# Decoder layer with top-k self-attention, gating, cross-attention and fused linear block

A Trainium2 kernel in raw Bass, and a series of changes to it. Each change is traced through the code, then its result is given.

The kernel runs a decoder layer over B batches, with one hand-written instruction stream per engine and counting semaphores between them; `at(batch, per_batch, n)` turns a batch and a step into a semaphore count. The compute engines run `body(0, True, False)`, a loop over the middle batches, `body(B - 1, False, True)` and a tail, and one `body(i)` interleaves the self-attention of batch `i` with the rest of batch `i - 1` and the front of batch `i + 1`. The tensor engine writes scores to `score_ps`, transposes to the two `T` banks and products to the two `A` banks. The scalar engine copies or exponentiates them into SBUF, the vector engine keeps the top 64 of 256 scores, normalises, mixes with the gate and takes statistics, and Pool does squares, norms and layernorms. The buffers `attnT`, `gate_e` and `y` are single, so each part of them must be read for one batch before the next batch overwrites it.

## The inputs

The reference program's inputs, by name, type and shape:

~~~text
x: float32 [32, 256, 512]
ctx_512: float32 [32, 256, 256]
L0_attn_Wq: float32 [512, 512]
L0_attn_bq: float32 [512]
L0_attn_Wk: float32 [512, 512]
L0_attn_bk: float32 [512]
L0_attn_Wv: float32 [512, 512]
L0_attn_bv: float32 [512]
L0_attn_Wo: float32 [512, 512]
L0_attn_bo: float32 [512]
L0_attn_Wt: float32 [512, 1]
L0_attn_bt: float32 [1]
L0_attn_Wg: float32 [512, 512]
L0_attn_bg: float32 [512]
L0_xattn_Wq: float32 [512, 512]
L0_xattn_bq: float32 [512]
L0_xattn_Wk: float32 [256, 512]
L0_xattn_bk: float32 [512]
L0_xattn_Wv: float32 [256, 512]
L0_xattn_bv: float32 [512]
L0_ffn_W: float32 [32, 512, 512]
L0_ffn_b: float32 [32, 512]
L0_ffn_ids: int32 [8]
L0_ffn_weights: float32 [8]
~~~

## The kernel

This version passes the check below. Parts that the changes do not touch are left out, as marked.

~~~python
from contextlib import ExitStack
import concourse.bass as bass
from concourse import mybir
P = 128
ALU = mybir.AluOpType
ACT = mybir.ActivationFunctionType
AX = mybir.AxisListType
F32 = mybir.dt.float32
BF16 = mybir.dt.bfloat16
I32 = mybir.dt.int32
KEEP_SHARE = 4
STRUCK = -1e30
LN_EPS = 1e-5
NORM_FLOOR = 1e-12
BQ, BK, BV, BG, BO, BVX, BF = range(7)
def at(batch, per_batch, n):
    return batch * per_batch + n
class Steps:
    def __init__(self, engine, sem):
        self.engine, self.sem, self.n = engine, sem, 0
    def mark(self, instruction):
        instruction.then_inc(self.sem, 1)
        self.n += 1
        return self.n
    def wait(self, n):
        self.engine.wait_ge(self.sem, n)
    def restart(self):
        if self.n:
            self.engine.wait_ge(self.sem, self.n)
            self.engine.sem_clear(self.sem)
        self.n = 0
def decoder_layer(nc, x, ctx, aWq, abq, aWk, abk, aWv, abv, aWo, abo, aWt, abt, aWg, abg,
                  xWq, xbq, xWk, xbk, xWv, xbv, fW, fb, fids, fweights, out):
    B, S, D = x.shape
    C = ctx.shape[2]
    H, DH = 16, D // 16
    NT = S // P
    KD, KC = D // P, C // P
    HQ = P // DH
    NQ = NT * (H // HQ)
    G = H // HQ
    ROUNDS = S // KEEP_SHARE // 8
    NW = fids.shape[0]
    assert NT == 2 and KD == 4 and KC == 2 and NQ == 8 and S == 256
    stack = ExitStack()
    with stack:
        def sb(name, shape, dt=F32):
            return stack.enter_context(nc.sbuf_tensor(name, shape, dt))
        def sem(name):
            return stack.enter_context(nc.semaphore(name))
        w_q, w_k, w_v, w_g, w_o = (sb(n, [P, KD, D]) for n in ("w_q", "w_k", "w_v", "w_g", "w_o"))
        w_a = sb("w_a", [P, KD, C])
        w_vx = sb("w_vx", [P, KC, D])
# ... lines 54 to 70 left out
        x_res = sb("x_res", [P, NT, D])
        xT = sb("xT", [P, KD, S])
        qk = sb("qk", [P, NT, 2 * D])
        sq = sb("sq", [P, NT, 2 * D])
# ... lines 75 to 116 left out
        score_ps = stack.enter_context(nc.psum_tensor("score_ps", [P, 2, HQ, S], F32))
        T = [stack.enter_context(nc.psum_tensor(f"turn_ps{i}", [P, 512], F32)) for i in range(2)]
        A = [stack.enter_context(nc.psum_tensor(f"acc_ps{i}", [P, 512], F32)) for i in range(2)]
# ... lines 120 to 139 left out
        s_v_f = sem("v_product")
        s_g_f = sem("gate_product")
        s_pt_f = sem("probs_turned")
        s_pv_f = sem("attn_product")
        s_o_f = sem("out_product")
        s_x1t_f = sem("x1_turned")
        s_a_f = sem("a_product")
# ... lines 147 to 166 left out
        s_pt = sem("probsT_ready")
        s_at = sem("attnT_ready")
        s_v = sem("v_copied")
        s_g = sem("gate_exp_ready")
        s_mix = sem("out_taken")
        s_y1 = sem("stats1_ready")
# ... lines 173 to 180 left out
        s_pc = sem("pcT_ready")
        s_y2 = sem("cross_taken")
        s_y2s = sem("stats2_ready")
        s_x2 = sem("x2_ready")
        s_x2t = sem("x2T_ready")
        s_y3 = sem("ffn_taken")
        s_y3s = sem("stats3_ready")
        s_x3 = sem("x3_ready")
        s_out = sem("out_stored")
        s_dve = sem("vector_step")
        s_pool = sem("pool_step")
        s_seq = sem("wait_carriers")
        x_v = x.rearrange("b (t p) d -> b p t d", p=P)
        c_v = ctx.rearrange("b (t p) d -> b p t d", p=P)
        o_v = out.rearrange("b (t p) d -> b p t d", p=P)
        def of(view, b):
            if isinstance(b, int):
                return view[b]
            return view[bass.ds(b, 1)].rearrange("u p t d -> (u p) t d")
        block = stack.enter_context(nc.Block())
        @block.sync
        def _(sp):
            def load_x(b):
                if not isinstance(b, int) or b:
                    sp.wait_ge(s_xt_f, at(b, NT, 0))
                sp.dma_start(x_in[:], of(x_v, b)).then_inc(s_x, 16)
            def load_for_back(b):
                if not isinstance(b, int) or b:
                    sp.wait_ge(s_y1, at(b, NT, 0))
                    sp.wait_ge(s_pc_f, at(b, 1, 0))
                sp.dma_start(x_res[:], of(x_v, b)).then_inc(s_res, 16)
                sp.dma_start(c_sb[:], of(c_v, b)).then_inc(s_c, 16)
            def store(b):
                sp.wait_ge(s_x3, at(b, NT, NT))
                sp.dma_start(of(o_v, b), x3).then_inc(s_out, 16)
            def setup():
                sp.dma_start(x_in[:], of(x_v, 0)).then_inc(s_x, 16)
                sp.dma_start(ids_sb[:], fids.rearrange("(a k) -> a k", a=1)).then_inc(s_ids, 16)
                sp.dma_start(raw_wq, xWq.rearrange("(a p) n -> p a n", p=P)).then_inc(s_rawx, 16)
                sp.dma_start(raw_wk, xWk.rearrange("(a p) n -> p a n", p=P)).then_inc(s_rawx, 16)
                sp.dma_start(f_w_wide[:], fweights.partition_broadcast(P)).then_inc(s_small, 16)
                sp.dma_start(f_w_col[:], fweights.rearrange("(k a) -> k a", a=1)).then_inc(s_small, 16)
                for n, b in enumerate((abq, abk, abv, abg, abo, xbv)):
                    sp.dma_start(bias_f32[:, n], b.partition_broadcast(3)).then_inc(s_small, 16)
                with nc.allow_non_contiguous_dma(reason="three short vectors, once"):
                    sp.dma_start(wt_cols[:], aWt.rearrange("(a p) n -> p (a n)", p=P)).then_inc(s_small, 16)
                    sp.dma_start(bq_cols[:], xbq.rearrange("(a p) -> p a", p=P)).then_inc(s_small, 16)
                sp.dma_start(neg_bt[:], abt.partition_broadcast(P)).then_inc(s_small, 16)
                sp.wait_ge(s_ids, 16)
                fW_v = fW.rearrange("n (a p) d -> n p a d", p=P)
                ids = [sp.value_load(ids_sb[0:1, k:k + 1], min_val=0, max_val=fW.shape[0] - 1) for k in range(NW)]
                for k, n in enumerate(ids):
                    sp.dma_start(f_b_rows[k:k + 1], fb[bass.ds(n, 1)]).then_inc(s_small, 16)
                for k, n in enumerate(ids):
                    if k >= 2:
                        sp.wait_ge(s_fused, k - 1)
                    sp.dma_start(f_stage[k % 2].rearrange("p (a d) -> p a d", a=KD),
                                 fW_v[bass.ds(n, 1)].rearrange("u p a d -> (u p) a d"))\
                      .then_inc(s_fload[k % 2], 16)
            setup()
            load_for_back(0)
            load_x(1)
            with sp.Fori(1, B - 1) as i:
                load_x(i + 1)
                load_for_back(i)
                store(i - 1)
            load_for_back(B - 1)
            store(B - 2)
            store(B - 1)
            sp.wait_ge(s_out, 16 * B)
        @block.gpsimd
        def _(pool):
            step = Steps(pool, s_pool)
            def setup():
                for w, src in ((w_q, aWq), (w_k, aWk), (w_v, aWv), (w_g, aWg), (w_o, aWo), (w_vx, xWv)):
                    pool.dma_start(w[:], src.rearrange("(a p) n -> p a n", p=P)).then_inc(s_wload, 16)
                pool.memset(ident[:], 0.0).then_inc(s_const0, 1)
                pool.memset(ones[:], 1.0).then_inc(s_const, 1)
                pool.memset(ones_rows[:], 1.0).then_inc(s_const, 1)
                pool.memset(minus_half[:], -0.5).then_inc(s_const, 1)
                pool.memset(qT[:], 0.0).then_inc(s_const, 1)
                pool.wait_ge(s_const0, 1)
                pool.affine_select(out=ident[:], in_=ident[:], compare_op=ALU.not_equal, fill=1.0,
                                   base=0, pattern=[[-1, P]], channel_multiplier=1).then_inc(s_const, 1)
                pool.wait_ge(s_const, 5)
            def squares(b):
                for n in range(2 * NT):
                    t, half = divmod(n, 2)
                    part = slice(half * D, half * D + D)
                    pool.wait_ge(s_qk, at(b, 2 * NT, n + 1))
                    pool.tensor_tensor(sq[:, t, part], qk[:, t, part], qk[:, t, part], ALU.mult)\
                        .then_inc(s_sq, 1)
            def norms(b):
                pool.wait_ge(s_ss, at(b, 1, 1))
                pool.sem_inc(s_seq, 1)
                step.wait(step.mark(pool.tensor_scalar(sumsq[:], sumsq[:], NORM_FLOOR ** 2, None, ALU.max)))
                pool.tensor_tensor(inv_norm[:].rearrange("p t h -> p (t h)"), sumsq[:].rearrange("p t h -> p (t h)"),
                                   minus_half[:], ALU.pow).then_inc(s_in, 1)
                pool.wait_ge(s_tn, at(b, 1, 1))
                for t in range(NT):
                    v = qk[:, t].rearrange("p (h d) -> p h d", d=DH)
                    pool.tensor_tensor(v, v, inv_norm[:, t].unsqueeze(2).to_broadcast([P, 2 * H, DH]), ALU.mult)\
                        .then_inc(s_qn, 1)
            def layernorm(b, stats_sem, dst, dst_sem, src, store_wait=None):
# ... lines 285 to 292 left out
                for t in range(NT):
                    pool.tensor_scalar(dst[:, t], src[:, t], rstd[:, t:t + 1], shift[:, t:t + 1],
                                       ALU.mult, ALU.add).then_inc(dst_sem, 1)
            def body(i, first, last):
                step.restart()
                if not first:
                    layernorm(i - 1, s_y1, x1, s_x1, y)
                    layernorm(i - 1, s_y2s, x2, s_x2, y)
                    layernorm(i - 1, s_y3s, x3, s_x3, y, at(i - 1, 16, 0))
                if not last:
                    squares(i + 1)
                    norms(i + 1)
            setup()
            squares(0)
            norms(0)
            body(0, True, False)
            with pool.Fori(1, B - 1) as i:
                body(i, False, False)
            body(B - 1, False, True)
            step.restart()
            layernorm(B - 1, s_y1, x1, s_x1, y)
            layernorm(B - 1, s_y2s, x2, s_x2, y)
            layernorm(B - 1, s_y3s, x3, s_x3, y, 16 * (B - 1))
        @block.scalar
        def _(act):
            def setup():
                n = 0
                for et in range(KD):
                    n += 1
                    act.wait_ge(s_fill, n)
                    act.activation(wqT[:, et], T[n % 2][:], ACT.Copy).then_inc(s_empty, 1)
                for e2 in range(KD // 2):
                    n += 1
                    act.wait_ge(s_fill, n)
                    act.activation(wkT[:, 2 * e2:2 * e2 + 2], T[n % 2][:].rearrange("p (a c) -> p a c", a=2),
                                   ACT.Copy).then_inc(s_empty, 1)
                for dt in range(KD):
                    n += 1
                    act.wait_ge(s_fill, n)
                    act.activation(w_a[:, dt], A[dt % 2][:, 0:C], ACT.Copy).then_inc(s_empty, 1)
                n += 1
                act.wait_ge(s_fill, n)
                act.activation(b_a[:], A[0][:, 0:KC], ACT.Copy).then_inc(s_empty, 1)
                n += 1
                act.wait_ge(s_fill, n)
                act.activation(bias_f32[:, BF], A[1][0:3, :], ACT.Copy).then_inc(s_empty, 1)
                for dt in range(KD):
                    n += 1
                    act.wait_ge(s_fill, n)
                    act.activation(w_f[:, dt], T[n % 2][:], ACT.Copy).then_inc(s_empty, 1)
                act.wait_ge(s_small, 16 * (11 + NW))
                act.activation(neg_bt[:], neg_bt[:], ACT.Copy, scale=-1.0).then_inc(s_empty, 1)
                act.wait_ge(s_empty, n + 1)
            def front_x(b):
                for t in range(NT):
                    act.wait_ge(s_xt_f, at(b, NT, t + 1))
                    act.activation(xT[:, :, t * P:t * P + P], T[t][:].rearrange("p (a k) -> p a k", a=KD),
                                   ACT.Copy).then_inc(s_xt, 1)
            def front_qk(b):
# ... lines 352 to 362 left out
            def front_turn(b):
                for t in range(NT):
                    part = slice(t * P, t * P + P)
                    act.wait_ge(s_qkt_f, at(b, 2 * NT, 2 * t + 1))
                    for j in range(HQ):
                        rows = slice(j * DH, j * DH + DH)
                        last = act.activation(qT[rows, j, :, part], T[0][rows].rearrange("p (g k) -> p g k", g=G),
                                              ACT.Copy)
                    last.then_inc(s_qkt, 1)
                    act.wait_ge(s_qkt_f, at(b, 2 * NT, 2 * t + 2))
                    act.activation(kT[:, :, part], T[1][:].rearrange("p (g k) -> p g k", g=G), ACT.Copy)\
                       .then_inc(s_qkt, 1)
            def take_scores(b, s):
                act.wait_ge(s_sc_f, at(b, NQ, s + 1))
                if s >= 2:
                    act.wait_ge(s_pr, at(b, NQ, s - 1))
                elif not (isinstance(b, int) and b == 0):
                    act.wait_ge(s_pr, at(b - 1, NQ, NQ + s - 1))
                act.activation(scores[:, s % 2], score_ps[:, s % 2], ACT.Copy).then_inc(s_sc, 1)
                if s >= 4:
                    act.wait_ge(s_pt_f, at(b, 2 * NQ, 2 * (s - 3)))
                elif not (isinstance(b, int) and b == 0):
                    act.wait_ge(s_pt_f, at(b - 1, 2 * NQ, 2 * (NQ + s - 3)))
                act.activation(probs[:, s % 4], score_ps[:, s % 2], ACT.Exp).then_inc(s_ex, 1)
            def take_probs(b, s):
                for half in range(2):
                    act.wait_ge(s_pt_f, at(b, 2 * NQ, 2 * s + half + 1))
                    if half == 0 and s >= 2:
                        act.wait_ge(s_pv_f, at(b, NQ, s - 1))
                    act.activation(probsT[:, s % 2, 2 * half:2 * half + 2],
                                   T[half][:].rearrange("p (h k n) -> p h k n", h=2, k=NT), ACT.Copy)\
                       .then_inc(s_pt, 1)
            def values(b):
                for t in range(NT):
                    act.wait_ge(s_v_f, at(b, NT, t + 1))
                    act.activation(v_sb[:, t], A[1 - t][:], ACT.Copy).then_inc(s_v, 1)
            def gates(b):
                for t in range(NT):
                    act.wait_ge(s_g_f, at(b, NT, t + 1))
                    act.activation(gate_e[:, t], A[1 - t][:], ACT.Exp, scale=-1.0).then_inc(s_g, 1)
            def turn_tiles(b, filled, dst, ready):
                for t in range(NT):
                    act.wait_ge(filled, at(b, NT, t + 1))
                    act.activation(dst[:, :, t * P:t * P + P], T[t][:].rearrange("p (a k) -> p a k", a=KD),
                                   ACT.Copy).then_inc(ready, 1)
            def cross_front(b):
                turn_tiles(b, s_x1t_f, x1T, s_x1t)
                for c in range(KC):
                    act.wait_ge(s_a_f, at(b, KC, c + 1))
                    act.activation(aT[:, c], A[c][:, 0:S], ACT.Identity, bias=b_a[:, c:c + 1]).then_inc(s_a, 1)
                act.wait_ge(s_ct_f, at(b, 1, 1))
                act.activation(cT[:], T[0][:].rearrange("p (c k) -> p c k", c=KC), ACT.Copy).then_inc(s_ct, 1)
            def cross_exp(b):
                for t in range(NT):
                    act.wait_ge(s_mx, at(b, NT, t + 1))
                    act.activation(p2[:, t], A[1 - t][:, 0:S], ACT.Exp, bias=neg_max[:, t:t + 1],
                                   accum_out=x_sum[:, t:t + 1]).then_inc(s_p2, 1)
            def cross_back(b):
                act.wait_ge(s_p2t_f, at(b, 1, 1))
                act.activation(p2T[:], T[0][:].rearrange("p (t k n) -> p t k n", t=NT, k=NT), ACT.Copy)\
                   .then_inc(s_p2t, 1)
                act.wait_ge(s_pc_f, at(b, 1, 1))
                act.activation(pcT[:], A[1][:].rearrange("p (c k) -> p c k", c=KC), ACT.Copy).then_inc(s_pc, 1)
            def body(i, first, last):
                if not first:
                    take_probs(i - 1, NQ - 1)
                values(i)
                take_scores(i, 1)
                for s in range(1, NQ):
                    take_probs(i, s - 1)
                    if not first and s == 2:
                        cross_front(i - 1)
                        cross_exp(i - 1)
                    if not first and s == 3:
                        cross_back(i - 1)
                    if s == 3:
                        gates(i)
                    if not first and s == 4:
                        turn_tiles(i - 1, s_x2t_f, x2T, s_x2t)
                    if not last and s == 4:
                        front_x(i + 1)
                    if s < NQ - 1:
                        take_scores(i, s + 1)
                    if not last and s == 5:
                        front_qk(i + 1)
                if not last:
                    front_turn(i + 1)
                    take_scores(i + 1, 0)
            setup()
            front_x(0)
            front_qk(0)
            front_turn(0)
            take_scores(0, 0)
            body(0, True, False)
            with act.Fori(1, B - 1) as i:
                body(i, False, False)
            body(B - 1, False, True)
            take_probs(B - 1, NQ - 1)
            cross_front(B - 1)
# ... lines 462 to 465 left out
        def _(pe):
            def turn(dst, parts):
                for n, part in enumerate(parts):
                    last = pe.transpose(dst[:, n * P:n * P + P], part, ident[:])
                return last
            def add_bias(dst, n):
                return pe.matmul(dst, ones_rows[:], bias_rows[:, n], start=False, stop=True)
            def setup():
                pe.wait_ge(s_const, 5)
                pe.wait_ge(s_rawx, 32)
                n = 0
                for et in range(KD):
                    n += 1
                    if n > 2:
                        pe.wait_ge(s_empty, n - 2)
                    turn(T[n % 2], [raw_wq[:, dt, et * P:et * P + P] for dt in range(KD)]).then_inc(s_fill, 1)
                for e2 in range(KD // 2):
                    n += 1
                    pe.wait_ge(s_empty, n - 2)
                    turn(T[n % 2], [raw_wk[:, ct, et * P:et * P + P] for et in (2 * e2, 2 * e2 + 1)
                                    for ct in range(KC)]).then_inc(s_fill, 1)
                pe.wait_ge(s_empty, n)
                for dt in range(KD):
                    n += 1
                    if dt >= 2:
                        pe.wait_ge(s_empty, n - 2)
                    for et in range(KD):
                        mm = pe.matmul(A[dt % 2][:, 0:C], wqT[:, et, dt * P:dt * P + P], wkT[:, et],
                                       start=et == 0, stop=et == KD - 1)
                    mm.then_inc(s_fill, 1)
                pe.wait_ge(s_small, 16 * (11 + NW))
                n += 1
                pe.wait_ge(s_empty, n - 1)
                for ct in range(KC):
                    for et in range(KD):
                        mm = pe.matmul(A[0][:, ct:ct + 1], wkT[:, et, ct * P:ct * P + P], bq_cols[:, et:et + 1],
                                       start=et == 0, stop=et == KD - 1)
                mm.then_inc(s_fill, 1)
                n += 1
                pe.wait_ge(s_wide, 1)
                pe.matmul(A[1][0:3, :], f_w_cols[:], f_b_rows[:], start=True, stop=True).then_inc(s_fill, 1)
                pe.wait_ge(s_fused, NW)
                pe.wait_ge(s_empty, n)
                for dt in range(KD):
                    n += 1
                    if dt >= 2:
                        pe.wait_ge(s_empty, n - 2)
                    turn(T[n % 2], [f_sum[:, ot * D + dt * P:ot * D + dt * P + P] for ot in range(KD)])\
                        .then_inc(s_fill, 1)
                pe.wait_ge(s_empty, n + 1)
                pe.wait_ge(s_bias, 1)
                pe.wait_ge(s_wload, 16 * 6)
            def project(dst, src, w, bias, t, kts=KD):
                for kt in range(kts):
                    pe.matmul(dst, src[:, kt, t * P:t * P + P], w[:, kt], start=kt == 0, stop=False)
                return add_bias(dst, bias)
            def front_x(b):
                pe.wait_ge(s_x, at(b, 16, 16))
                for t in range(NT):
                    turn(T[t], [x_in[:, t, kt * P:kt * P + P] for kt in range(KD)]).then_inc(s_xt_f, 1)
            def front_temp(b):
                pe.wait_ge(s_xt, at(b, NT, NT))
                for kt in range(KD):
                    mm = pe.matmul(A[0][:, 0:S], wt_wide[:, kt], xT[:, kt], start=kt == 0, stop=kt == KD - 1)
                mm.then_inc(s_tmp_f, 1)
            def front_qk(b):
                for t in range(NT):
                    for half, (w, bias) in enumerate(((w_q, BQ), (w_k, BK))):
                        if t == 0 and half == 1:
                            pe.wait_ge(s_tmp, at(b, 1, 1))
                        if t == 1:
                            pe.wait_ge(s_qk, at(b, 2 * NT, half + 1))
                        project(A[1 - half][:], xT, w, bias, t).then_inc(s_qk_f, 1)
            def front_turn(b):
                for t in range(NT):
                    pe.wait_ge(s_qn, at(b, NT, t + 1))
                    for half in range(2):
                        if t == 1:
                            pe.wait_ge(s_qkt, at(b, 2 * NT, half + 1))
                        turn(T[half], [qk[:, t, half * D + g * P:half * D + g * P + P] for g in range(G)])\
                            .then_inc(s_qkt_f, 1)
            def make_scores(b, s):
                t, g = divmod(s, G)
                if s >= 2:
                    pe.wait_ge(s_ex, at(b, NQ, s - 1))
                elif not (isinstance(b, int) and b == 0):
                    pe.wait_ge(s_ex, at(b - 1, NQ, NQ + s - 1))
                if s == 0:
                    pe.wait_ge(s_qkt, at(b, 2 * NT, 2 * NT))
                for j in range(HQ):
                    mm = pe.matmul(score_ps[:, s % 2, j], qT[:, j, g, t * P:t * P + P], kT[:, g],
                                   start=True, stop=True)
                mm.then_inc(s_sc_f, 1)
            def turn_probs(b, s):
                pe.wait_ge(s_pr, at(b, NQ, s + 1))
                for half in range(2):
                    turn(T[half], [probs[:, s % 4, h, kh * P:kh * P + P] for h in (2 * half, 2 * half + 1)
                                   for kh in range(NT)]).then_inc(s_pt_f, 1)
            def attend(b, s, bank):
                t, g = divmod(s, G)
                pe.wait_ge(s_pt, at(b, 2 * NQ, 2 * s + 2))
                for part in range(2):
                    for j in range(HQ):
                        h = g * HQ + j
                        for kh in range(NT):
                            w = v_sb[:, kh, h * DH:h * DH + DH] if part == 0 else ones[:, 0:DH]
                            mm = pe.matmul(A[bank][j * DH:j * DH + DH, part * P:part * P + P], w,
                                           probsT[:, s % 2, j, kh], start=kh == 0, stop=kh == NT - 1)
                mm.then_inc(s_pv_f, 1)
            def body(i, first, last):
                prev = i - 1
                if not first:
                    turn_probs(prev, NQ - 1)
                    pe.wait_ge(s_at, at(prev, NQ, NQ - 1))
                    attend(prev, NQ - 1, 0)
                if first:
                    pe.wait_ge(s_qk, at(0, 2 * NT, 2 * NT))
                for t in range(NT):
                    if t == 1 and not first:
                        pe.wait_ge(s_at, at(prev, NQ, NQ))
                    project(A[1 - t][:], xT, w_v, BV, t).then_inc(s_v_f, 1)
                make_scores(i, 1)
                turn_probs(i, 0)
                pe.wait_ge(s_v, at(i, NT, NT))
                attend(i, 0, 1)
                if not first:
                    pe.wait_ge(s_at, at(prev, NQ, NQ))
                    project(A[0][:], attnT, w_o, BO, 0).then_inc(s_o_f, 1)
                    pe.wait_ge(s_at, at(i, NQ, 1))
                    project(A[1][:], attnT, w_o, BO, 1).then_inc(s_o_f, 1)
                make_scores(i, 2)
                turn_probs(i, 1)
                if not first:
                    pe.wait_ge(s_mix, at(prev, NT, 1))
                attend(i, 1, 0)
                if not first:
                    cross_front(i, prev)
                make_scores(i, 3)
                turn_probs(i, 2)
                pe.wait_ge(s_at, at(i, NQ, 2))
                if not first:
                    pe.wait_ge(s_p2, at(prev, NT, NT))
                attend(i, 2, 0)
                if not first:
                    cross_back(i, prev)
                    pe.wait_ge(s_y2, at(prev, NT, NT))
                else:
                    pe.wait_ge(s_at, at(i, NQ, 3))
                for t in range(NT):
                    project(A[1 - t][:], xT, w_g, BG, t).then_inc(s_g_f, 1)
                make_scores(i, 4)
                turn_probs(i, 3)
                pe.wait_ge(s_g, at(i, NT, 2))
                attend(i, 3, 0)
                if not first:
                    ffn(i, prev)
                if not last:
                    pe.wait_ge(s_pt, at(i, 2 * NQ, 8))
                    if not first:
                        pe.wait_ge(s_x2t, at(prev, NT, NT))
                    front_x(i + 1)
                make_scores(i, 5)
                if not last:
                    pe.wait_ge(s_xt, at(i + 1, NT, NT))
                turn_probs(i, 4)
                if not first:
                    pe.wait_ge(s_y3, at(prev, NT, 1))
                attend(i, 4, 1)
                if not last:
                    if first:
                        pe.wait_ge(s_at, at(i, NQ, 4))
                    else:
                        pe.wait_ge(s_y3, at(prev, NT, 2))
                    front_temp(i + 1)
                make_scores(i, 6)
                if not last:
                    pe.wait_ge(s_at, at(i, NQ, 5))
                    front_qk(i + 1)
                turn_probs(i, 5)
                if not last:
                    pe.wait_ge(s_qk, at(i + 1, 2 * NT, 2 * NT))
                else:
                    pe.wait_ge(s_at, at(i, NQ, 5))
                attend(i, 5, 1)
                make_scores(i, 7)
                turn_probs(i, 6)
                if last:
                    pe.wait_ge(s_y3, at(prev, NT, 2))
                attend(i, 6, 0)
                if not last:
                    pe.wait_ge(s_pt, at(i, 2 * NQ, 14))
                    front_turn(i + 1)
                    make_scores(i + 1, 0)
            def cross_front(i, b):
# ... lines 660 to 665 left out
                for c in range(KC):
                    if c == 0 and i is not None:
                        pe.wait_ge(s_at, at(i, NQ, 2))
                    if c == 1:
                        pe.wait_ge(s_mix, at(b, NT, 2))
# ... lines 671 to 684 left out
            def cross_back(i, b):
                pe.wait_ge(s_p2n, at(b, NT, NT))
                if i is not None:
                    pe.wait_ge(s_pt, at(i, 2 * NQ, 6))
                turn(T[0], [p2[:, t, kh * P:kh * P + P] for t in range(NT) for kh in range(NT)])\
                    .then_inc(s_p2t_f, 1)
                pe.wait_ge(s_p2t, at(b, 1, 1))
                for c in range(KC):
                    for kh in range(NT):
                        mm = pe.matmul(A[1][:, c * S:c * S + S], c_sb[:, kh, c * P:c * P + P], p2T[:, :, kh],
                                       start=kh == 0, stop=kh == NT - 1)
                mm.then_inc(s_pc_f, 1)
                pe.wait_ge(s_pc, at(b, 1, 1))
                if i is not None:
                    pe.wait_ge(s_at, at(i, NQ, 3))
                for t in range(NT):
                    project(A[t][:], pcT, w_vx, BVX, t, KC).then_inc(s_xv_f, 1)
            def ffn(i, b):
                pe.wait_ge(s_x2, at(b, NT, NT))
                for t in range(NT):
                    if i is not None:
                        pe.wait_ge(s_pt, at(i, 2 * NQ, 7 + t))
                    turn(T[t], [x2[:, t, kt * P:kt * P + P] for kt in range(KD)]).then_inc(s_x2t_f, 1)
                pe.wait_ge(s_x2t, at(b, NT, NT))
                pe.wait_ge(s_y2, at(b, NT, 2))
                project(A[1][:], x2T, w_f, BF, 0).then_inc(s_f_f, 1)
                if i is not None:
                    pe.wait_ge(s_at, at(i, NQ, 4))
                project(A[0][:], x2T, w_f, BF, 1).then_inc(s_f_f, 1)
            setup()
            front_x(0)
            front_temp(0)
            front_qk(0)
            front_turn(0)
            make_scores(0, 0)
            body(0, True, False)
            with pe.Fori(1, B - 1) as i:
                body(i, False, False)
            body(B - 1, False, True)
            turn_probs(B - 1, NQ - 1)
            pe.wait_ge(s_at, at(B - 1, NQ, NQ - 1))
            attend(B - 1, NQ - 1, 0)
            pe.wait_ge(s_at, at(B - 1, NQ, NQ))
            project(A[0][:], attnT, w_o, BO, 0).then_inc(s_o_f, 1)
            project(A[1][:], attnT, w_o, BO, 1).then_inc(s_o_f, 1)
            pe.wait_ge(s_mix, at(B - 1, NT, NT))
            cross_front(None, B - 1)
            cross_back(None, B - 1)
            pe.wait_ge(s_y2, at(B - 1, NT, NT))
            ffn(None, B - 1)
        @block.vector
        def _(dve):
            step = Steps(dve, s_dve)
            def setup():
                dve.wait_ge(s_const, 5)
                dve.wait_ge(s_small, 16 * (11 + NW))
                dve.tensor_scalar(f_w_cols[:], ones[0:NW, 0:3], f_w_col[:], None, ALU.mult).then_inc(s_wide, 1)
                for kt in range(KD):
                    n = step.mark(dve.tensor_scalar(wt_wide[:, kt], ones[:], wt_cols[:, kt:kt + 1], None, ALU.mult))
                for k in range(NW):
                    dve.wait_ge(s_fload[k % 2], 16 * (k // 2 + 1))
                    w = f_w_wide[:, k:k + 1]
                    if k == 0:
                        dve.tensor_scalar(f_sum, f_stage[0], w, None, ALU.mult).then_inc(s_fused, 1)
                    else:
                        dve.wait_ge(s_fused, k)
                        dve.scalar_tensor_tensor(out=f_sum, in0=f_stage[k % 2], scalar=w, in1=f_sum,
                                                 op0=ALU.mult, op1=ALU.add).then_inc(s_fused, 1)
                dve.wait_ge(s_empty, 12)
                for n in range(3):
                    m = step.mark(dve.tensor_copy(bias_part, bias_f32))
                    step.wait(m)
                    if n == 0:
                        m = step.mark(dve.tensor_scalar(bias_rows[:], bias_part, ident[0:3, 0:1], None, ALU.mult))
                    else:
                        m = step.mark(dve.scalar_tensor_tensor(
                            out=bias_rows[:], in0=bias_part, scalar=ident[0:3, n:n + 1], in1=bias_rows[:],
                            op0=ALU.mult, op1=ALU.add))
                    if n < 2:
                        m = step.mark(dve.tensor_tensor(bias_f32, bias_f32, bias_part, ALU.subtract))
                    step.wait(m)
                dve.sem_inc(s_bias, 1)
# ... lines 767 to 778 left out
            def keep_top(b, s):
                dve.wait_ge(s_sc, at(b, NQ, s + 1))
                dve.sem_inc(s_seq, 1)
                struck = [0] * HQ
                for r in range(ROUNDS):
                    found = []
                    for j in range(HQ):
                        if struck[j]:
                            step.wait(struck[j])
                        found.append(step.mark(dve.max(top8[:, j], scores[:, s % 2, j])))
                    for j in range(HQ):
                        step.wait(found[j])
                        struck[j] = step.mark(dve.match_replace(scores[:, s % 2, j], top8[:, j],
                                                                scores[:, s % 2, j], STRUCK))
                step.wait(struck[-1])
                dve.wait_ge(s_ex, at(b, NQ, s + 1))
                dve.scalar_tensor_tensor(out=probs[:, s % 4], in0=scores[:, s % 2], scalar=STRUCK / 2,
                                         in1=probs[:, s % 4], op0=ALU.is_le, op1=ALU.mult).then_inc(s_pr, 1)
            def normalise(b, s, bank):
                t, g = divmod(s, G)
                dve.wait_ge(s_pv_f, at(b, NQ, s + 1))
                step.wait(step.mark(dve.reciprocal(inv_sum[:], A[bank][:, P:2 * P])))
                dve.tensor_tensor(attnT[:, g, t * P:t * P + P], A[bank][:, 0:P], inv_sum[:], ALU.mult)\
                   .then_inc(s_at, 1)
            def statistics(t, ready):
                step.wait(step.mark(dve.bn_stats(stats[:, t], y[:, t])))
                dve.bn_aggr(mean_var[:, t], stats[:, t]).then_inc(ready, 1)
            def mixing(b):
                dve.wait_ge(s_res, at(b, 16, 16))
                dve.wait_ge(s_x3, at(b, NT, 0))
                for t in range(NT):
                    step.wait(step.mark(dve.tensor_scalar(gate_e[:, t], gate_e[:, t], 1.0, None, ALU.add)))
                    step.wait(step.mark(dve.reciprocal(gate_e[:, t], gate_e[:, t])))
                    dve.wait_ge(s_o_f, at(b, NT, t + 1))
                    dve.tensor_tensor(mix[:], A[t][:], x_res[:, t], ALU.subtract).then_inc(s_mix, 1)
                    dve.wait_ge(s_mix, at(b, NT, t + 1))
                    step.wait(step.mark(dve.tensor_tensor(mix[:], mix[:], gate_e[:, t], ALU.mult)))
                    step.wait(step.mark(dve.scalar_tensor_tensor(out=y[:, t], in0=x_res[:, t], scalar=2.0,
                                                                 in1=mix[:], op0=ALU.mult, op1=ALU.add)))
                    statistics(t, s_y1)
            def cross_max(b):
                for t in range(NT):
                    dve.wait_ge(s_s2_f, at(b, NT, t + 1))
                    dve.tensor_reduce(neg_max[:, t:t + 1], A[1 - t][:, 0:S], AX.X, ALU.max, negate=True)\
                       .then_inc(s_mx, 1)
            def cross_scale(b):
                for t in range(NT):
                    dve.wait_ge(s_p2, at(b, NT, t + 1))
                    step.wait(step.mark(dve.reciprocal(x_inv[:, t:t + 1], x_sum[:, t:t + 1])))
                    dve.tensor_scalar(p2[:, t], p2[:, t], x_inv[:, t:t + 1], None, ALU.mult).then_inc(s_p2n, 1)
            def cross_add(b):
                for t in range(NT):
                    dve.wait_ge(s_xv_f, at(b, NT, t + 1))
                    dve.tensor_tensor(y[:, t], A[t][:], x1[:, t], ALU.add).then_inc(s_y2, 1)
                    dve.wait_ge(s_y2, at(b, NT, t + 1))
                    statistics(t, s_y2s)
            def ffn_add(b):
                for t in range(NT):
                    dve.wait_ge(s_f_f, at(b, NT, t + 1))
                    dve.tensor_tensor(y[:, t], A[1 - t][:], x2[:, t], ALU.add).then_inc(s_y3, 1)
                    dve.wait_ge(s_y3, at(b, NT, t + 1))
                    statistics(t, s_y3s)
            PV_BANK = [1, 0, 0, 0, 1, 1, 0, 0]
            def body(i, first, last):
                step.restart()
                prev = i - 1
                if not first:
                    normalise(prev, NQ - 1, PV_BANK[NQ - 1])
                keep_top(i, 0)
                for s in range(1, NQ):
                    keep_top(i, s)
                    if s == 1 and not first:
                        dve.wait_ge(s_o_f, at(prev, NT, 1))
                    normalise(i, s - 1, PV_BANK[s - 1])
                    if not first:
                        if s == 1:
                            mixing(prev)
                        if s == 2:
                            cross_max(prev)
                            cross_scale(prev)
                        if s == 3:
                            cross_add(prev)
                        if s == 4:
                            ffn_add(prev)
                    if s == 5 and not last:
                        front_norms(i + 1)
            setup()
            front_norms(0)
            body(0, True, False)
            step.restart()
            with dve.Fori(1, B - 1) as i:
                body(i, False, False)
                step.restart()
            body(B - 1, False, True)
            step.restart()
            normalise(B - 1, NQ - 1, 0)
# ... lines 875 to 879 left out
_INS = ['x', 'ctx_512', 'L0_attn_Wq', 'L0_attn_bq', 'L0_attn_Wk', 'L0_attn_bk', 'L0_attn_Wv', 'L0_attn_bv',
# ... lines 881 to 883 left out
def kernel(**inputs):
    import numpy as _np
    import concourse.bacc as _bacc
    from concourse import mybir as _mybir
    from concourse.bass_utils import run_bass_kernel_spmd as _run
    nc = _bacc.Bacc("TRN2", target_bir_lowering=False, num_devices=1)
    arrays, args = {}, []
    for name in _INS:
        a = _np.ascontiguousarray(inputs[name])
        arrays[f"in_{name}_dram"] = a
        args.append(nc.dram_tensor(f"in_{name}_dram", a.shape, _mybir.dt.from_np(a.dtype), kind="ExternalInput").ap())
    shape = inputs['x'].shape
    args.append(nc.dram_tensor("out_0_dram", shape, _mybir.dt.float32, kind="ExternalOutput").ap())
# ... lines 897 to 900 left out
~~~

## The check

Each version is built for the chip and then run in the instruction-level simulator with its race detector on. The run must end, and the outputs must be finite and agree with the reference within bounds. A version can fail by a data race (a PSUM bank conflict among them), a semaphore race, a deadlock, NaN or inf, wrong values, a read of memory that it has not written, or a refusal by the build. The simulator fills memory that was never written with NaN and refuses most reads of bytes that still belong to an earlier tile.

## Change 1, to the kernel above

This one passes the check and is taken as given; some later changes start from it.

~~~diff
--- before.py
+++ after.py
@@ -198,6 +198,14 @@
                 return view[b]
             return view[bass.ds(b, 1)].rearrange("u p t d -> (u p) t d")
         block = stack.enter_context(nc.Block())
+        def run(engine, setup, front, body, back):
+            setup()
+            front(0)
+            body(0, True, False)
+            with engine.Fori(1, B - 1) as i:
+                body(i, False, False)
+            body(B - 1, False, True)
+            back(B)
         @block.sync
         def _(sp):
             def load_x(b):
@@ -237,6 +245,17 @@
                     sp.dma_start(f_stage[k % 2].rearrange("p (a d) -> p a d", a=KD),
                                  fW_v[bass.ds(n, 1)].rearrange("u p a d -> (u p) a d"))\
                       .then_inc(s_fload[k % 2], 16)
+            def front(b):
+                load_for_back(b)
+            def body(i, first, last):
+                if not last:
+                    load_x(i + 1)
+                if not first:
+                    store(i - 1)
+                if not last:
+                    load_for_back_next(i)
+            def load_for_back_next(i):
+                pass
             setup()
             load_for_back(0)
             load_x(1)
~~~

## Change 2, to the kernel above

~~~diff
--- before.py
+++ after.py
@@ -590,6 +590,7 @@
                 attend(i, 0, 1)
                 if not first:
                     pe.wait_ge(s_at, at(prev, NQ, NQ))
+                    pe.wait_ge(s_g, at(i, NT, 2))
                     project(A[0][:], attnT, w_o, BO, 0).then_inc(s_o_f, 1)
                     pe.wait_ge(s_at, at(i, NQ, 1))
                     project(A[1][:], attnT, w_o, BO, 1).then_inc(s_o_f, 1)
~~~

The change makes the tensor engine wait for `s_g` to reach `at(i, NT, 2)` before the first output projection of the previous batch in `body`. Two things are to be checked: whether both gate products of batch `i` that `gates(i)` consumes are issued ahead of this wait, and whether the scalar engine can reach `gates(i)` without work that the tensor engine issues after the wait.

In `body` the gate products, `project(A[1 - t][:], xT, w_g, BG, t).then_inc(s_g_f, 1)`, stand after `attend(i, 2, 0)` and `cross_back(i, prev)`, below the new wait. In `body(1)`, the first with `first` false, the wait asks for `at(1, 2, 2)` = 4. `gates(0)` has raised `s_g` to 2, and `gates(1)` needs the two products that the tensor engine has not issued yet.

The scalar engine calls `gates(i)` at `s == 3`. Ahead of it, at the end of `s == 1`, stands `take_scores(i, 2)`, which waits for `s_sc_f` at `at(1, 8, 3)` = 11. Eight score products of batch 0 with `make_scores(1, 0)` and `make_scores(1, 1)` give 10. The eleventh is `make_scores(i, 2)`, also below the new wait.

The circle is closed: the tensor engine waits for `s_g` from the scalar engine, which waits for `s_sc_f` from the tensor engine. The vector engine stops at `dve.wait_ge(s_o_f, at(prev, NT, 1))`, because the output projection is held too.

Verdict: it deadlocks.

Result: the version deadlocked.

~~~text
DeadlockException: Deadlock detected!
simulate(): machine quiescent with 40 timeline(s) still parked — deadlock:
  core 0 I-1609: parked on DeviceAcquire { device: Engine { engine: PE, component: WAIT_STAGE }, role: OTHER, parts: DeviceParts { mask: 65535, mode: 0 } }
  core 0 I-1609: parked on SemWait { wait: SyncWait { sync_type: semaphore, id: 151, ant_name: Some("gate_exp_ready"), wait_mode: sem_ge_reg, wait_value: None, wait_reg: Some("PE_tmp_1583") }, receive_overhead_ns: 29 }
  core 0 I-1610: parked on DeviceAcquire { device: Engine { engine: PE, component: WAIT_STAGE }, role: OTHER, parts: DeviceParts { mask: 65535, mode: 0 } }
  core 0 I-1611: parked on DeviceAcquire { device: Engine { engine: PE, component: WAIT_STAGE }, role: OTHER, parts: DeviceParts { mask: 65535, mode: 0 } }
[cut]
~~~

## Change 3, on top of change 1

~~~diff
--- before.py
+++ after.py
@@ -447,6 +447,7 @@
                     take_probs(i - 1, NQ - 1)
                 values(i)
                 take_scores(i, 1)
+                gates(i)
                 for s in range(1, NQ):
                     take_probs(i, s - 1)
                     if not first and s == 2:
@@ -454,8 +455,6 @@
                         cross_exp(i - 1)
                     if not first and s == 3:
                         cross_back(i - 1)
-                    if s == 3:
-                        gates(i)
                     if not first and s == 4:
                         turn_tiles(i - 1, s_x2t_f, x2T, s_x2t)
                     if not last and s == 4:
@@ -541,6 +540,8 @@
             def front_x(b):
                 pe.wait_ge(s_x, at(b, 16, 16))
                 for t in range(NT):
+                    if t == 0 and not (isinstance(b, int) and b == 0):
+                        pass
                     turn(T[t], [x_in[:, t, kt * P:kt * P + P] for kt in range(KD)]).then_inc(s_xt_f, 1)
             def front_temp(b):
                 pe.wait_ge(s_xt, at(b, NT, NT))
@@ -604,17 +605,23 @@
                         pe.wait_ge(s_at, at(prev, NQ, NQ))
                     project(A[1 - t][:], xT, w_v, BV, t).then_inc(s_v_f, 1)
                 make_scores(i, 1)
+                for t in range(NT):
+                    pe.wait_ge(s_v, at(i, NT, t + 1))
+                    project(A[1 - t][:], xT, w_g, BG, t).then_inc(s_g_f, 1)
                 turn_probs(i, 0)
-                pe.wait_ge(s_v, at(i, NT, NT))
+                pe.wait_ge(s_g, at(i, NT, 1))
                 attend(i, 0, 1)
                 if not first:
                     pe.wait_ge(s_at, at(prev, NQ, NQ))
+                    pe.wait_ge(s_g, at(i, NT, 2))
                     project(A[0][:], attnT, w_o, BO, 0).then_inc(s_o_f, 1)
                     pe.wait_ge(s_at, at(i, NQ, 1))
                     project(A[1][:], attnT, w_o, BO, 1).then_inc(s_o_f, 1)
                 make_scores(i, 2)
                 turn_probs(i, 1)
-                if not first:
+                if first:
+                    pe.wait_ge(s_g, at(i, NT, 2))
+                else:
                     pe.wait_ge(s_mix, at(prev, NT, 1))
                 attend(i, 1, 0)
                 if not first:
@@ -627,14 +634,12 @@
                 attend(i, 2, 0)
                 if not first:
                     cross_back(i, prev)
-                    pe.wait_ge(s_y2, at(prev, NT, NT))
-                else:
-                    pe.wait_ge(s_at, at(i, NQ, 3))
-                for t in range(NT):
-                    project(A[1 - t][:], xT, w_g, BG, t).then_inc(s_g_f, 1)
                 make_scores(i, 4)
                 turn_probs(i, 3)
-                pe.wait_ge(s_g, at(i, NT, 2))
+                if first:
+                    pe.wait_ge(s_at, at(i, NQ, 3))
+                else:
+                    pe.wait_ge(s_y2, at(prev, NT, 1))
                 attend(i, 3, 0)
                 if not first:
                     ffn(i, prev)
~~~

The change moves the gate products and `gates(i)` to just after the value products and rearranges the tensor engine's waits around the attention and output products. Two things are to be checked: whether `mixing(i - 1)` has finished with `gate_e` before `gates(i)` writes it, and whether the `s_at` or `s_y2` wait before `attend(i, 3, 0)` ensures that `A[0]` has been read out.

`gates(i)` now follows `take_scores(i, 1)` and raises `s_g` to 2i + 2. `pe.wait_ge(s_g, at(i, NT, 2))` precedes `project(A[0][:], attnT, w_o, BO, 0)`, which raises `s_o_f`. `dve.wait_ge(s_o_f, at(prev, NT, 1))` precedes `normalise(i, 0)` and `mixing(prev)`. Every access to `gate_e` is ordered, with `gates(i)` first and `mixing(i - 1)` second, so batch `i - 1` is mixed with the gate of batch `i`.

`mixing` also rewrites `gate_e` in place as 1 / (1 + e). In `body(B - 1)` `mixing(B - 2)` does this to the gate of batch `B - 1`, whose own mixing then adds 1 and takes the reciprocal again. No batch gets its right gate.

Before `attend(i, 3, 0)`, the last reader of `A[0]` in the first batch is `normalise(0, 2)`, which raises `s_at` to 3. In later batches it is `cross_add` with t = 0, which raises `s_y2` to `at(prev, NT, 1)`. The waits match, so this place holds. Nothing races or stalls there, and the wrong gate passes through `y` to the output.

Verdict: it gives wrong values.

Result: the version gave wrong values.

~~~text
output 0 (32, 256, 512): relative error 1.315e-01 (under 2e-2 is asked for); farthest at (31, 37, 508): -0.6274064779281616 for -2.2071573734283447
~~~

## Change 4, on top of change 1

~~~diff
--- before.py
+++ after.py
@@ -447,6 +447,7 @@
                     take_probs(i - 1, NQ - 1)
                 values(i)
                 take_scores(i, 1)
+                gates(i)
                 for s in range(1, NQ):
                     take_probs(i, s - 1)
                     if not first and s == 2:
@@ -454,8 +455,6 @@
                         cross_exp(i - 1)
                     if not first and s == 3:
                         cross_back(i - 1)
-                    if s == 3:
-                        gates(i)
                     if not first and s == 4:
                         turn_tiles(i - 1, s_x2t_f, x2T, s_x2t)
                     if not last and s == 4:
@@ -541,6 +540,8 @@
             def front_x(b):
                 pe.wait_ge(s_x, at(b, 16, 16))
                 for t in range(NT):
+                    if t == 0 and not (isinstance(b, int) and b == 0):
+                        pass
                     turn(T[t], [x_in[:, t, kt * P:kt * P + P] for kt in range(KD)]).then_inc(s_xt_f, 1)
             def front_temp(b):
                 pe.wait_ge(s_xt, at(b, NT, NT))
@@ -604,17 +605,23 @@
                         pe.wait_ge(s_at, at(prev, NQ, NQ))
                     project(A[1 - t][:], xT, w_v, BV, t).then_inc(s_v_f, 1)
                 make_scores(i, 1)
+                for t in range(NT):
+                    pe.wait_ge(s_v, at(i, NT, t + 1))
+                    project(A[1 - t][:], xT, w_g, BG, t).then_inc(s_g_f, 1)
                 turn_probs(i, 0)
-                pe.wait_ge(s_v, at(i, NT, NT))
+                pe.wait_ge(s_g, at(i, NT, 1))
                 attend(i, 0, 1)
                 if not first:
                     pe.wait_ge(s_at, at(prev, NQ, NQ))
+                    pe.wait_ge(s_g, at(i, NT, 2))
                     project(A[0][:], attnT, w_o, BO, 0).then_inc(s_o_f, 1)
                     pe.wait_ge(s_at, at(i, NQ, 1))
                     project(A[1][:], attnT, w_o, BO, 1).then_inc(s_o_f, 1)
                 make_scores(i, 2)
                 turn_probs(i, 1)
-                if not first:
+                if first:
+                    pe.wait_ge(s_g, at(i, NT, 2))
+                else:
                     pe.wait_ge(s_mix, at(prev, NT, 1))
                 attend(i, 1, 0)
                 if not first:
@@ -627,14 +634,12 @@
                 attend(i, 2, 0)
                 if not first:
                     cross_back(i, prev)
-                    pe.wait_ge(s_y2, at(prev, NT, NT))
-                else:
-                    pe.wait_ge(s_at, at(i, NQ, 3))
-                for t in range(NT):
-                    project(A[1 - t][:], xT, w_g, BG, t).then_inc(s_g_f, 1)
                 make_scores(i, 4)
                 turn_probs(i, 3)
-                pe.wait_ge(s_g, at(i, NT, 2))
+                if first:
+                    pe.wait_ge(s_at, at(i, NQ, 3))
+                else:
+                    pe.wait_ge(s_y2, at(prev, NT, 1))
                 attend(i, 3, 0)
                 if not first:
                     ffn(i, prev)
@@ -824,7 +829,6 @@
                 dve.bn_aggr(mean_var[:, t], stats[:, t]).then_inc(ready, 1)
             def mixing(b):
                 dve.wait_ge(s_res, at(b, 16, 16))
-                dve.wait_ge(s_x3, at(b, NT, 0))
                 for t in range(NT):
                     step.wait(step.mark(dve.tensor_scalar(gate_e[:, t], gate_e[:, t], 1.0, None, ALU.add)))
                     step.wait(step.mark(dve.reciprocal(gate_e[:, t], gate_e[:, t])))
~~~

The change moves the gate products and `gates(i)` to just after the value products, adjusts the tensor engine's waits, and drops the `s_x3` wait from `mixing`. Two things are to be checked: whether `mixing(i - 1)` has finished with `gate_e` before `gates(i)` writes it, and whether the preceding batch's `x3` layernorm has read `y` before `mixing` writes it, the last batch included.

`gates(i)` now stands before `take_probs(i, 0)`. The output projection waits for `s_g`, and the vector engine waits for the projection's `s_o_f` ahead of `mixing(i - 1)`. So `gate_e` holds batch `i` by then, an ordered write with a wrong value that only a comparison of outputs would show.

`mixing(b)` writes `y`, which Pool's `x3` layernorm of batch `b - 1` reads. Through `b = B - 2` a chain still orders them: Pool runs `norms(i + 1)` after the `x3` layernorm of `i - 1`, and `s_qn` leads through `front_turn` and `make_scores` to `keep_top(i + 1, 0)`, ahead of `mixing(i)`.

Pool's `body(B - 1, False, True)` ends with the `x3` layernorm of `B - 2`; no norms follow. `mixing(B - 1)` still waits for `s_res`, whose load follows `s_y1` and `s_pc_f` of `B - 2`, and for `s_o_f`, whose chain last meets Pool at `s_x2` in `ffn`. The `x3` read of `y[:, 0]` comes after that `x2`, so it is unordered with the write. This race stops the program before outputs are compared.

Verdict: it fails with a data race.

Result: the version failed with a data race.

~~~text
RaceCondition: Single-core race (core 0)
WRITE(after_cross) without proper synchronization with prior op READ(after_cross) which is Pool instruction #830, but this WRITE is only synchronized with Pool instructions through #825.
Prior Instruction I-455 :  PL TensorScalarPtr wait:S[pool_step]>=12 out=[dt.float32@after_cross_set+1024:[[2048, 128], [1, 512]]] in=[dt.float32@after_cross_set:[[2048, 128], [1, 512]], dt.float32@rstd_set:[[2, 128], [1, 1]], dt.float32@shift_set:[[2, 128], [1, 1]]] op0=AluOpType.mult reverse0=False op1=AluOpType.add reverse1=False apply_transpose=False is_tensor_scalar_addr=False is_scalar_tensor_tensor=False is_tensor_tensor_scan=False negate_second_output=False  update:S[x3_ready]++1
[cut]
~~~
